# A change to a kernel

A Trainium2 kernel in Tile for eight cores. Each change is traced through the code before it is run; then its result is given, and at the end why.

## The inputs

From the reference program:

~~~python
kernel_name = 'mk_flamingo_gated_d1_seqx_r4_2bcc33'
~~~

The reference program's inputs, by name, type and shape, before any split over the cores:

~~~text
x: bfloat16 [8, 256, 512]
ctx_2048: bfloat16 [8, 256, 512]
mask_Bx1x2048_fk1: bfloat16 [8, 1, 512]
g_xattn: bfloat16 [1]
g_ffn: bfloat16 [1]
L0_xattn_Wq: bfloat16 [256, 256]
L0_xattn_bq: bfloat16 [256]
L0_xattn_Wk: bfloat16 [256, 256]
L0_xattn_bk: bfloat16 [256]
L0_xattn_Wv: bfloat16 [256, 256]
L0_xattn_bv: bfloat16 [256]
L0_ffn_Wr: bfloat16 [32, 512]
L0_ffn_U: bfloat16 [32, 512, 16]
L0_ffn_V: bfloat16 [32, 16, 512]
L0_ffn_attr: bfloat16 [32, 32]
L0_ffn_Wa: bfloat16 [1, 32]
~~~

## The kernel

This version passes the check below.

~~~python
from concourse import bass, mybir
from concourse.libnrt import PhysicalAddress
from concourse.masks import make_identity
from concourse.replica_groups import get_dma_mask_from_physical
import concourse.tile as tile
F32 = mybir.dt.float32
BF16 = mybir.dt.bfloat16
ALU = mybir.AluOpType
ACTF = mybir.ActivationFunctionType
ET = mybir.EngineType
AX = mybir.AxisListType
R8 = ("core_a", "core_b", "hbm")
T = 512
EPS = 1e-5
def input_shard_spec():
    return {
        "x": (R8, None, None),
        "ctx_2048": (R8, None, None),
        "mask_Bx1x2048_fk1": (R8, None, None),
    }
def logical_to_phys(logical, node):
    for k in range(128):
        pa = PhysicalAddress.from_phys(k, node_id=node)
        if pa.to_logical() == logical:
            return pa
    raise AssertionError(logical)
def kernel(tc: tile.TileContext, ins: dict, outs: list) -> None:
    nc = tc.nc
    x_d, c_d, m_d = ins["x"], ins["ctx_2048"], ins["mask_Bx1x2048_fk1"]
    out = outs[0]
    V, G, S, P = nc.vector, nc.gpsimd, nc.scalar, nc.tensor
    FG = [(0, 128), (128, 64), (192, 64)]
    with (
        tc.sbuf_pool(name="const", bufs=1) as cp,
        tc.sbuf_pool(name="work", bufs=2) as wp,
        tc.sbuf_pool(name="epool", bufs=6) as ep,
        tc.psum_pool(name="ps_s", bufs=3) as ps_s,
        tc.psum_pool(name="ps_acc", bufs=1) as ps_acc,
        tc.psum_pool(name="ps_w", bufs=1) as ps_w,
    ):
        x_sb = cp.tile([128, 2, T], BF16, name="x_sb")
        ctx_sb = cp.tile([128, 2, T], BF16, name="ctx_sb")
        w_sb = cp.tile([128, 3, 2, 256], BF16, name="w_sb")
        nc.sync.dma_start(out=x_sb[:, 0], in_=x_d[0, 0:128, :])
        S.dma_start(out=x_sb[:, 1], in_=x_d[0, 128:256, :])
        nc.sync.dma_start(out=w_sb[:, 0], in_=ins["L0_xattn_Wk"].rearrange("(a p) c -> p a c", p=128))
        S.dma_start(out=w_sb[:, 1], in_=ins["L0_xattn_Wq"].rearrange("(a p) c -> p a c", p=128))
        nc.sync.dma_start(out=ctx_sb[:], in_=c_d[0].rearrange("(a p) t -> p a t", p=128))
        S.preload_act_table_set("natural_log_exp_and_others")
        nc.sync.dma_start(out=w_sb[:, 2], in_=ins["L0_xattn_Wv"].rearrange("(a p) c -> p a c", p=128))
        ident = cp.tile([128, 128], BF16, name="ident")
        ones = cp.tile([128, 128], BF16, name="ones")
        bpad = cp.tile([1, 2, 16, 32], BF16, name="bpad")
        wT = cp.tile([128, 2, 2, 16, 32], BF16, name="wT")
        V.memset(bpad[:], 0.0)
        V.memset(ones[:], 1.0)
        V.memset(bpad[:, 0, :, 16:17], 1.0)
        V.memset(bpad[:, 1, :, 17:18], 999424.0)
        V.memset(wT[:], 0.0)
        eps_t = cp.tile([128, 1], F32, name="eps_t")
        V.memset(eps_t[:], EPS)
        ones_t = cp.tile([128, 128], BF16, name="ones_t")
        V.memset(ones_t[:], 1.0 / T)
        mhalf = cp.tile([128, 1], F32, name="mhalf")
        V.memset(mhalf[:], -0.5)
        bvb = cp.tile([128, 256], BF16, name="bvb")
        msk = cp.tile([128, 4], BF16, name="msk")
        gg = cp.tile([128, 2], BF16, name="gg")
        for bi, nm in enumerate(("L0_xattn_bk", "L0_xattn_bq")):
            G.dma_start(out=bpad[:, bi, :, 0:16], in_=ins[nm].rearrange("(o h d) -> o h d", o=1, d=16))
        G.affine_select(ident[:], ones[:], [[-1, 128]], ALU.is_equal, 0.0, base=0, channel_multiplier=1)
        G.dma_start(out=msk[:], in_=m_d[0, 0].rearrange("(p c) -> p c", c=4))
        G.dma_start(out=bvb[:], in_=ins["L0_xattn_bv"].rearrange("(o c) -> o c", o=1).broadcast_to([128, 256]))
        G.dma_start(out=gg[:, 0:1], in_=ins["g_xattn"].rearrange("(o c) -> o c", o=1).broadcast_to([128, 1]))
        G.dma_start(out=gg[:, 1:2], in_=ins["g_ffn"].rearrange("(o c) -> o c", o=1).broadcast_to([128, 1]))
        wr_sb = cp.tile([32, T], BF16, name="wr_sb")
        nc.sync.dma_start(out=wr_sb[:], in_=ins["L0_ffn_Wr"][:, :])
        attr_sb = cp.tile([32, 32], BF16, name="attr_sb")
        nc.sync.dma_start(out=attr_sb[:], in_=ins["L0_ffn_attr"][:, :])
        wa_sb = cp.tile([32, 1], BF16, name="wa_sb")
        nc.sync.dma_start(out=wa_sb[:], in_=ins["L0_ffn_Wa"].rearrange("o a -> a o"))
        xg = []
        for g, (lo, n) in enumerate(FG[0:2]):
            xt = cp.tile([n, T], BF16, name=f"xg{g}")
            nc.sync.dma_start(out=xt[:], in_=x_d[0, lo : lo + n, :])
            xg.append(xt)
        u_sb = cp.tile([128, 32, 64], BF16, name="u_sb")
        nc.sync.dma_start(out=u_sb[:], in_=ins["L0_ffn_U"].rearrange("s (p c) r -> p s (c r)", c=4))
        v_sb = cp.tile([128, 4, T], BF16, name="v_sb")
        for qq in range(4):
            nc.sync.dma_start(
                out=v_sb[32 * qq : 32 * qq + 32],
                in_=ins["L0_ffn_V"].rearrange("s (m q) h -> q s m h", q=4)[qq],
            )
        st = cp.tile([128, 2, V.BN_STATS_DIM], F32, name="st")
        mv = cp.tile([128, 2, 2], F32, name="mv")
        xn = cp.tile([128, 2, T], BF16, name="xn")
        rstd = cp.tile([128, 2], F32, name="rstd")
        wvT = cp.tile([128, 2, 256], BF16, name="wvT")
        bias = cp.tile([128, 8], F32, name="bias")
        kT = cp.tile([128, 4, T], BF16, name="kT")
        qT = cp.tile([128, 4, T], BF16, name="qT")
        vaug = cp.tile([128, 4, 16, 17], BF16, name="vaug")
        def w_half(wi, o, pool, tag, eng):
            pt = pool.tile([128, 2, 128], BF16, name="pt", tag=tag)
            for a in range(2):
                P.transpose(pt[:, a], w_sb[:, wi, o, a * 128 : (a + 1) * 128], ident[:])
            eng(wT[:, wi, :, 8 * o : 8 * o + 8, 0:16], pt[:].rearrange("p a (h d) -> p a h d", d=16))
        def project(i, which, pool, tag, act=False):
            src = ctx_sb if which == 0 else xn
            dst = kT if which == 0 else qT
            pp = pool.tile([128, T], F32, name="pp", tag=tag)
            for a in range(2):
                P.matmul(
                    pp[:],
                    wT[:, which, a].rearrange("p h d -> p (h d)")[:, i * 128 : (i + 1) * 128],
                    src[:, a],
                    start=a == 0,
                    stop=a == 1,
                )
            kq[i, which] = pp
            if act is not None:
                evac_kq(i, which, act)
        kq = {}
        def evac_kq(i, which, act):
            pp = kq.pop((i, which))
            dst = kT if which == 0 else qT
            o = dst[:, i].rearrange("k (c p) -> k c p", c=4)
            r = pp[:].rearrange("k (p c) -> k c p", c=4)
            b = bias[:, 4 * which + i : 4 * which + i + 1]
            if act == "split":
                S.activation(o[:, 0:2], r[:, 0:2], ACTF.Identity, bias=b)
                V.tensor_scalar(o[:, 2:4], r[:, 2:4], b, None, ALU.add)
            elif act:
                S.activation(o, r, ACTF.Identity, bias=b)
            else:
                V.tensor_scalar(o, r, b, None, ALU.add)
        def v_weights(pool, tag):
            pt = pool.tile([128, 2, 256], BF16, name="ptv", tag=tag)
            for a in range(2):
                for o in range(2):
                    P.transpose(pt[:, a, o * 128 : (o + 1) * 128], w_sb[:, 2, o, a * 128 : (a + 1) * 128], ident[:])
            V.tensor_copy(wvT[:], pt[:])
        bvm = cp.tile([128, 4, 256], BF16, name="bvm")
        def project_v():
            pp = ps_s.tile([128, 4, 256], F32, name="ppv", tag="sp")
            for c in range(4):
                for a in range(2):
                    P.matmul(
                        pp[:, c],
                        ctx_sb[:, a].rearrange("k (p c) -> k c p", c=4)[:, c],
                        wvT[:, a],
                        start=a == 0,
                        stop=a == 1,
                    )
            return pp
        def evac_v(pp):
            for c in range(4):
                V.scalar_tensor_tensor(
                    vaug[:, c, :, 0:16],
                    pp[:, c].rearrange("p (h d) -> p h d", d=16),
                    msk[:, c : c + 1],
                    bvm[:, c].rearrange("p (h d) -> p h d", d=16),
                    ALU.mult,
                    ALU.add,
                )
        tg = cp.tile([128, 2], F32, name="tg")
        tmg = cp.tile([128, 4], F32, name="tmg")
        def gates():
            V.tensor_scalar(tg[:], tg[:], 1.0, None, ALU.add)
            V.reciprocal(tg[:], tg[:])
            V.tensor_scalar(tg[:], tg[:], -2.0, 1.0, ALU.mult, ALU.add)
            V.tensor_scalar(tmg[:], msk[:], tg[:, 0:1], None, ALU.mult)
        xc = cp.tile([128, 2, T], BF16, name="xc")
        xcT = cp.tile([128, 4, 256], BF16, name="xcT")
        wrT = cp.tile([128, 4, 32], BF16, name="wrT")
        aw = cp.tile([128, 32], F32, name="aw")
        def prep_x():
            pt = ps_w.tile([128, 2, 4, 128], BF16, name="ptx", tag="w")
            for a in range(2):
                for c in range(4):
                    P.transpose(pt[:, a, c], xc[:, a].rearrange("k (p c) -> k c p", c=4)[:, c], ident[:])
            for a in range(2):
                V.tensor_copy(xcT[:, :, a * 128 : (a + 1) * 128], pt[:, a])
        def prep_router():
            pt = ps_w.tile([128, 5, 32], BF16, name="ptr", tag="w")
            for c in range(4):
                P.transpose(pt[:, c], wr_sb[:].rearrange("k (p c) -> k c p", c=4)[:, c], ident[0:32, 0:32])
            P.transpose(pt[0:32, 4], attr_sb[:], ident[0:32, 0:32])
            V.tensor_copy(wrT[:], pt[:, 0:4])
            atT = cp.tile([32, 32], BF16, name="atT")
            V.tensor_copy(atT[:], pt[0:32, 4])
            war = cp.tile([32, 128], BF16, name="war")
            V.tensor_copy(war[:], wa_sb[:].broadcast_to([32, 128]))
            pz = ps_w.tile([128, 32], F32, name="pz", tag="w")
            P.matmul(pz[:], war[:], atT[:], start=True, stop=True)
            awl = cp.tile([128, 32], F32, name="awl")
            V.tensor_copy(awl[:], pz[:])
            S.activation(aw[:], awl[:], ACTF.Exp, scale=-1.0)
        def router_gate():
            V.tensor_scalar(aw[:], aw[:], 1.0, None, ALU.add)
            V.reciprocal(aw[:], aw[:])
        uc = cp.tile([128, 4, T], BF16, name="uc")
        def prep_u(c):
            V.tensor_copy(
                uc[:, c].rearrange("p (r s) -> p r s", r=16),
                u_sb[:, :, c * 16 : (c + 1) * 16].rearrange("p s r -> p r s"),
            )
        at_t = [cp.tile([128, 4, n], BF16, name=f"at{g}") for g, (lo, n) in enumerate(FG)]
        x2_t = [cp.tile([128, 4, n], BF16, name=f"x2_{g}") for g, (lo, n) in enumerate(FG)]
        xz_t = [cp.tile([128, 4, n], BF16, name=f"xz{g}") for g, (lo, n) in enumerate(FG)]
        sq_t = [cp.tile([128, 4, n], BF16, name=f"sq{g}") for g, (lo, n) in enumerate(FG)]
        GRP = [(0, 0), (0, 64), (1, 0), (2, 0)]
        lands = [cp.tile([n, 8, T], BF16, name=f"land{g}") for g, (lo, n) in enumerate(FG)]
        with tc.collective(
            replica_groups=[list(range(8))], shared_outs=[l[:] for l in lands], sems=3
        ) as cc:
            es = {}
            accs = {}
            def burst(n, hold=False):
                i, c = divmod(n, 4)
                held = None
                for pair in range(2):
                    sp = ps_s.tile([128, 2, T], F32, name="sp", tag="sp")
                    for jj in range(2):
                        j = pair * 2 + jj
                        P.matmul(
                            sp[:, jj],
                            kT[32 * j : 32 * j + 32, i, c * 128 : (c + 1) * 128],
                            qT[32 * j : 32 * j + 32, i, :],
                            start=True,
                            stop=True,
                        )
                    e = ep.tile([128, 2, T], BF16, name="e")
                    es[n, pair] = e
                    def act(e=e, sp=sp):
                        S.activation(e[:], sp[:], ACTF.Exp, scale=0.25)
                    if hold and pair == 1:
                        held = act
                    else:
                        act()
                return held
            def pv(n, pair):
                i, c = divmod(n, 4)
                first = c == 0 and pair == 0
                if first:
                    accs[i] = ps_acc.tile([128, T], F32, name="acc", tag="acc")
                av = accs[i][:, 0:272].rearrange("p (c h e) -> p c h e", c=4, h=4)
                e = es.pop((n, pair))
                for jj in range(2):
                    j = pair * 2 + jj
                    for tcn in range(4):
                        P.matmul(
                            av[:, tcn, j],
                            e[:, jj, tcn * 128 : (tcn + 1) * 128],
                            vaug[:, c, 4 * i + j],
                            start=first and jj == 0 and tcn == 0,
                            stop=pair == 1 and c == 3 and jj == 1 and tcn == 3,
                            skip_group_check=True,
                        )
            def normalise(i, last):
                g, off = GRP[i]
                av = accs[i][:, 0:272].rearrange("p (c h e) -> p c h e", c=4, h=4)
                at, x2 = (t[:, :, off : off + 64] for t in (at_t[g], x2_t[g]))
                r = wp.tile([128, 4, 4], F32, name="r")
                V.tensor_scalar(r[:], av[:, :, :, 16], 1e-36, None, ALU.max)
                V.reciprocal(r[:], r[:])
                V.tensor_tensor(r[:], r[:], tmg[:].unsqueeze(2).broadcast_to([128, 4, 4]), ALU.mult)
                V.tensor_tensor(
                    at.rearrange("p c (h d) -> p c h d", d=16),
                    av[:, :, :, 0:16],
                    r[:].unsqueeze(3).broadcast_to([128, 4, 4, 16]),
                    ALU.mult,
                )
                E = V if last else G
                E.tensor_tensor(x2, at, xcT[:, :, 64 * i : 64 * i + 64], ALU.add)
            def ffn(g):
                lo, n = FG[g]
                last = g == 2
                at, x2, xz, sq = at_t[g], x2_t[g], xz_t[g], sq_t[g]
                def bank(shape, nm):
                    if last:
                        return ps_s.tile(shape, F32, name=nm, tag="sp")
                    return ps_w.tile(shape, F32, name=nm, tag="w")
                def attn_back(dst, start):
                    for c in range(4):
                        P.matmul(
                            dst.rearrange("k (p c) -> k c p", c=4)[:, c], at[:, c], ident[:], start=start and c == 0,
                            stop=not start and c == 3, skip_group_check=True,
                        )
                if last:
                    stt = bank([128, T], "stt")[:]
                    hub = bank([128, T], "hub")[:]
                else:
                    stt = hub = bank([128, T], "stt")[:]
                mean, sc, ss = stt[:, 0:n], stt[0:n, 128:160], stt[0:n, 160:161]
                if n == 64:
                    hu = hub[:, 192:448].rearrange("k (m t) -> k m t", m=4)
                for c in range(4):
                    P.matmul(mean, ones_t[:], at[:, c], start=c == 0, stop=c == 3)
                V.tensor_tensor(xz[:], x2[:], mean.unsqueeze(1).broadcast_to([128, 4, n]), ALU.subtract)
                V.tensor_tensor(sq[:], xz[:], xz[:], ALU.mult)
                if not last:
                    yield
                for c in range(4):
                    P.matmul(sc, xz[:, c], wrT[:, c], start=c == 0, stop=c == 3)
                for c in range(4):
                    P.matmul(ss, sq[:, c], ones_t[:, 0:1], start=c == 0, stop=c == 3)
                if n == 128:
                    scs = wp.tile([n, 33], F32, name=f"scs{g}")
                    V.tensor_copy(scs[:], stt[0:n, 128:161])
                    sc, ss = scs[:, 0:32], scs[:, 32:33]
                def hidden(hu, ms=range(4)):
                    for m in ms:
                        for c in range(4):
                            P.matmul(
                                hu[:, m],
                                uc[:, c, m * 128 : (m + 1) * 128],
                                xz[:, c],
                                start=c == 0,
                                stop=c == 3,
                            )
                if last:
                    hidden(hu)
                rs = wp.tile([n, 1], F32, name=f"rs{g}")
                if last:
                    S.activation(rs[:], ss, ACTF.Ln, bias=eps_t[0:n])
                    S.activation(rs[:], rs[:], ACTF.Exp, scale=-0.5)
                else:
                    var = wp.tile([n, 1], F32, name=f"var{g}")
                    V.tensor_scalar(var[:], ss, EPS, None, ALU.add)
                    G.tensor_tensor(rs[:], var[:], mhalf[0:n], ALU.pow)
                m8 = wp.tile([n, 8], F32, name=f"m8{g}")
                V.max(m8[:], sc)
                d = wp.tile([n, 32], F32, name=f"d{g}")
                V.tensor_scalar(d[:], sc, m8[:, 0:1], None, ALU.subtract)
                p = wp.tile([n, 32], F32, name=f"p{g}")
                z = wp.tile([n, 1], F32, name=f"z{g}")
                S.activation(p[:], d[:], ACTF.Exp, scale=rs[:], accum_out=z[:])
                hus = wp.tile([128, 4, n], BF16, name=f"hus{g}")
                if not last:
                    yield
                    if n == 128:
                        hu = bank([128, 4, n], "hu")[:]
                        hidden(hu, range(2))
                        yield
                        hidden(hu, range(2, 4))
                    else:
                        hidden(hu)
                V.tensor_copy(hus[:], hu)
                if last:
                    gx = hub[:, 448 : 448 + n]
                    xa = ps_acc.tile([n, T], F32, name="xa", tag="acc")[:]
                    P.matmul(xa, ident[:, 64:128], x_sb[:, 1], start=True, stop=False, skip_group_check=True)
                    attn_back(xa, False)
                    xs = wp.tile([n, T], F32, name=f"xs{g}")
                    S.copy(xs[:], xa)
                elif n == 64:
                    yield
                mp = wp.tile([n, 4, 32], BF16, name=f"mp{g}")
                s2 = wp.tile([n, 1], F32, name=f"s2{g}")
                ga = wp.tile([n, 1], F32, name=f"ga{g}")
                junk = wp.tile([n, 32], F32, name=f"junk{g}")
                hg = wp.tile([128, 4, n], BF16, name=f"hg{g}")
                V.scalar_tensor_tensor(
                    mp[:],
                    sc.unsqueeze(1).broadcast_to([n, 4, 32]),
                    m8[:, 1:2],
                    p[:].unsqueeze(1).broadcast_to([n, 4, 32]),
                    ALU.is_ge,
                    ALU.mult,
                    accum_out=s2[:],
                )
                def expand(src):
                    P.matmul(gx, src[:].rearrange("k q s -> k (q s)"), ident[0:n, 0:n], start=True, stop=True)
                    V.tensor_tensor(hg[:], gx.unsqueeze(1).broadcast_to([128, 4, n]), hus[:], ALU.mult)
                if last:
                    expand(mp)
                V.scalar_tensor_tensor(junk[:], mp[:, 0], 4.0, aw[0:n], ALU.mult, ALU.mult, accum_out=ga[:])
                rr = wp.tile([n, 1], F32, name=f"rr{g}")
                co = wp.tile([n, 1], F32, name=f"co{g}")
                rt = wp.tile([n, 1], F32, name=f"rt{g}")
                V.scalar_tensor_tensor(rr[:], z[:], 4e-8, s2[:], ALU.mult, ALU.add)
                V.tensor_tensor(rt[:], rs[:], tg[0:n, 1:2], ALU.mult)
                V.reciprocal(rr[:], rr[:])
                V.tensor_tensor(rt[:], rt[:], rr[:], ALU.mult)
                V.scalar_tensor_tensor(co[:], ga[:], 0.8, rr[:], ALU.mult, ALU.mult)
                V.scalar_tensor_tensor(co[:], co[:], 3.6, rt[:], ALU.add, ALU.mult)
                if not last:
                    mpc = wp.tile([n, 4, 32], BF16, name=f"mpc{g}")
                    V.tensor_scalar(mpc[:], mp[:], co[:], None, ALU.mult)
                    yield
                    gx = bank([128, n], "gx")[:]
                    expand(mpc)
                    yield
                y = bank([n, T], "y")
                yo = wp.tile([n, T], BF16, name=f"yo{g}")
                if not last:
                    attn_back(y[:], True)
                for m in range(4):
                    P.matmul(y[:], hg[:, m], v_sb[:, m], start=last and m == 0, stop=m == 3, skip_group_check=True)
                if last:
                    V.scalar_tensor_tensor(yo[:], y[:], co[:], xs[:], ALU.mult, ALU.add)
                else:
                    V.tensor_tensor(yo[:], y[:], xg[g][:], ALU.add)
                send(g, yo)
            def send(g, yo):
                lo, n = FG[g]
                sem = cc.sems[g]
                for arm in tc.SwitchCoreId([ET.Pool, ET.SP], n=128):
                    base = arm.logical - arm.logical % 8
                    rank = arm.logical % 8
                    pas = [logical_to_phys(base + r, arm.node_id_4) for r in range(8)]
                    masks = [get_dma_mask_from_physical(pa.phys, pas[0].phys) for pa in pas]
                    if rank:
                        cc.remote_dma(
                            lands[g][:, rank],
                            yo[:],
                            remote_sem=sem,
                            pid=pas[0].pnc,
                            routing_id=pas[0].rid,
                            dma_engine_mask=masks[rank],
                        )
                    else:
                        if g == 0:
                            cc.wait_entry_barrier(synchronizes=[l[:] for l in lands])
                        nc.sync.dma_start(out=out[0, lo : lo + n, :], in_=yo[:])
                        cc.wait_inc(sem, sum(bin(m).count("1") for m in masks[1:]), acquire=[lands[g][:]])
                        nc.sync.dma_start(
                            out=out[1:8, lo : lo + n, :].rearrange("b t h -> t b h"), in_=lands[g][:, 1:8]
                        )
            with tc.manual_schedule(engines={ET.PE, ET.DVE, ET.Activation}):
                warm = ps_w.tile([128, T], F32, name="warm", tag="w")
                def warm_up(k):
                    for _ in range(k):
                        P.matmul(warm[:, 0:128], ones[:], ones[:], start=True, stop=True)
                warm_up(26)
                V.bn_stats(st[:, 0], x_sb[:, 0])
                V.bn_stats(st[:, 1], x_sb[:, 1])
                for a in range(2):
                    V.bn_aggr(mv[:, a], st[:, a : a + 1])
                S.activation(rstd[:], mv[:, :, 1], ACTF.Ln, bias=eps_t[:])
                S.activation(rstd[:], rstd[:], ACTF.Exp, scale=-0.5)
                w_half(0, 0, ps_s, "sp", V.tensor_copy)
                w_half(1, 0, ps_s, "sp", S.copy)
                warm_up(4)
                for a in range(2):
                    V.tensor_scalar(xn[:, a], x_sb[:, a], mv[:, a, 0:1], rstd[:, a : a + 1], ALU.subtract, ALU.mult)
                project(0, 0, ps_s, "sp", act=None)
                warm_up(2)
                bps = ps_acc.tile([128, 8], F32, name="bps", tag="acc")
                for n in range(8):
                    P.matmul(
                        bps[:, n : n + 1],
                        bpad[:, n // 4].rearrange("o h d -> o (h d)")[:, (n % 4) * 128 : (n % 4 + 1) * 128],
                        ones[0:1, 0:1],
                        start=True,
                        stop=True,
                    )
                S.copy(bias[:], bps[:])
                evac_kq(0, 0, False)
                project(0, 1, ps_s, "sp", act=True)
                v_weights(ps_w, "w")
                for c in range(4):
                    G.tensor_copy(vaug[:, c, :, 16], msk[:, c : c + 1].broadcast_to([128, 16]))
                    V.tensor_scalar(bvm[:, c], bvb[:], msk[:, c : c + 1], None, ALU.mult)
                burst(0)
                ppv = project_v()
                w_half(0, 1, ps_w, "w", V.tensor_copy)
                w_half(1, 1, ps_acc, "acc", V.tensor_copy)
                evac_v(ppv)
                for a in range(2):
                    V.tensor_scalar(xc[:, a], x_sb[:, a], mv[:, a, 0:1], None, ALU.subtract)
                def dummy(k):
                    wd = ps_w.tile([128, T], F32, name="wd", tag="w")
                    for _ in range(k):
                        P.matmul(wd[:], ident[:], x_sb[:, 0], start=True, stop=True)
                gens = {}
                def step(g):
                    def run():
                        if g not in gens:
                            gens[g] = ffn(g)
                        next(gens[g], None)
                    return run
                def proj(i, w):
                    return lambda: project(i, w, ps_w, "w")
                def u(c):
                    return lambda: prep_u(c)
                def gate_exp():
                    S.activation(tg[:], gg[:], ACTF.Exp, scale=2.0)
                fill = {
                    0: [proj(1, 0), gate_exp],
                    1: [proj(1, 1)],
                    2: [prep_x, gates],
                    3: [lambda: dummy(1), prep_router, u(0), u(1)],
                    4: [proj(2, 0)],
                    5: [proj(2, 1), u(2)],
                    6: [proj(3, 0), router_gate, u(3)],
                    7: [proj(3, 1)],
                    8: [lambda: dummy(2)],
                    9: [step(0), lambda: dummy(1)],
                    10: [step(0)],
                    11: [step(0)],
                    13: [step(1)],
                    14: [step(1)],
                    15: [step(1)],
                }
                late = {8: [step(0)], 9: [step(0)], 10: [step(0)], 12: [step(1)], 13: [step(1)], 14: [step(1)]}
                for n in range(16):
                    held = burst(n + 1, hold=n in (9, 13)) if n < 15 else None
                    edge = n > 0 and n % 4 == 0
                    if edge:
                        pv(n - 1, 1)
                        normalise(n // 4 - 1, False)
                    for f in fill.get(n, []):
                        f()
                    if held:
                        held()
                    if n > 1 and n % 4 == 1:
                        pv(n - 1, 0)
                    if n > 0 and not edge:
                        pv(n - 1, 1)
                    if not edge:
                        pv(n, 0)
                    for f in late.get(n, []):
                        f()
                pv(15, 1)
                normalise(3, True)
                step(2)()
~~~

## The check

Each version is built for the chip and then run in the instruction-level simulator with its race detector on. The run must end, and the outputs must be finite and agree with the reference within bounds. A version can fail by a data race, a semaphore race, a deadlock, NaN or inf, wrong values, a read of memory that it has not written, or a refusal by the build. The simulator fills memory that was never written with NaN and refuses most reads of bytes that still belong to an earlier tile. Tile gives a tile its slot at its first write; tiles of one tag take their slots in the order in which the code first writes them, while other ready work may be reordered; a deadlock over slots is found when the kernel is built.

## Change 1, to the kernel above

~~~diff
--- before.py
+++ after.py
@@ -80,7 +80,7 @@
         wa_sb = cp.tile([32, 1], BF16, name="wa_sb")
         nc.sync.dma_start(out=wa_sb[:], in_=ins["L0_ffn_Wa"].rearrange("o a -> a o"))
         xg = []
-        for g, (lo, n) in enumerate(FG[0:2]):
+        for g, (lo, n) in enumerate(FG[0:1]):
             xt = cp.tile([n, T], BF16, name=f"xg{g}")
             nc.sync.dma_start(out=xt[:], in_=x_d[0, lo : lo + n, :])
             xg.append(xt)
@@ -272,7 +272,7 @@
                     r[:].unsqueeze(3).broadcast_to([128, 4, 4, 16]),
                     ALU.mult,
                 )
-                E = V if last else G
+                E = V if i >= 2 else G
                 E.tensor_tensor(x2, at, xcT[:, :, 64 * i : 64 * i + 64], ALU.add)
             def ffn(g):
                 lo, n = FG[g]
@@ -334,19 +334,18 @@
                 V.max(m8[:], sc)
                 d = wp.tile([n, 32], F32, name=f"d{g}")
                 V.tensor_scalar(d[:], sc, m8[:, 0:1], None, ALU.subtract)
+                if not last:
+                    yield
                 p = wp.tile([n, 32], F32, name=f"p{g}")
                 z = wp.tile([n, 1], F32, name=f"z{g}")
                 S.activation(p[:], d[:], ACTF.Exp, scale=rs[:], accum_out=z[:])
                 hus = wp.tile([128, 4, n], BF16, name=f"hus{g}")
+                if g == 1:
+                    yield
                 if not last:
-                    yield
                     if n == 128:
                         hu = bank([128, 4, n], "hu")[:]
-                        hidden(hu, range(2))
-                        yield
-                        hidden(hu, range(2, 4))
-                    else:
-                        hidden(hu)
+                    hidden(hu)
                 V.tensor_copy(hus[:], hu)
                 if last:
                     gx = hub[:, 448 : 448 + n]
@@ -355,7 +354,7 @@
                     attn_back(xa, False)
                     xs = wp.tile([n, T], F32, name=f"xs{g}")
                     S.copy(xs[:], xa)
-                elif n == 64:
+                elif g == 0:
                     yield
                 mp = wp.tile([n, 4, 32], BF16, name=f"mp{g}")
                 s2 = wp.tile([n, 1], F32, name=f"s2{g}")
@@ -395,12 +394,18 @@
                     yield
                 y = bank([n, T], "y")
                 yo = wp.tile([n, T], BF16, name=f"yo{g}")
-                if not last:
+                if g == 1:
+                    P.matmul(y[:], ident[:, 0:64], x_sb[:, 1], start=True, stop=False, skip_group_check=True)
+                    attn_back(y[:], False)
+                    yield
+                elif g == 0:
                     attn_back(y[:], True)
                 for m in range(4):
                     P.matmul(y[:], hg[:, m], v_sb[:, m], start=last and m == 0, stop=m == 3, skip_group_check=True)
                 if last:
                     V.scalar_tensor_tensor(yo[:], y[:], co[:], xs[:], ALU.mult, ALU.add)
+                elif g == 1:
+                    S.copy(yo[:], y[:])
                 else:
                     V.tensor_tensor(yo[:], y[:], xg[g][:], ALU.add)
                 send(g, yo)
@@ -498,16 +503,19 @@
                     6: [proj(3, 0), router_gate, u(3)],
                     7: [proj(3, 1)],
                     8: [lambda: dummy(2)],
-                    9: [step(0), lambda: dummy(1)],
+                    9: [lambda: dummy(1)],
                     10: [step(0)],
                     11: [step(0)],
+                    12: [step(0)],
                     13: [step(1)],
                     14: [step(1)],
-                    15: [step(1)],
+                    15: [lambda: dummy(2)],
                 }
-                late = {8: [step(0)], 9: [step(0)], 10: [step(0)], 12: [step(1)], 13: [step(1)], 14: [step(1)]}
+                late = {8: [step(0)], 9: [step(0)], 11: [step(0)], 13: [step(1)], 15: [step(1), step(1)]}
                 for n in range(16):
-                    held = burst(n + 1, hold=n in (9, 13)) if n < 15 else None
+                    if n == 14:
+                        step(1)()
+                    held = burst(n + 1, hold=n == 10) if n < 15 else None
                     edge = n > 0 and n % 4 == 0
                     if edge:
                         pv(n - 1, 1)
@@ -525,5 +533,6 @@
                     for f in late.get(n, []):
                         f()
                 pv(15, 1)
+                step(1)()
                 normalise(3, True)
                 step(2)()
~~~

### Trace

1. The hunks in order:
 - `xg` shrinks to one tile, for g=0.
 - `E = V if i >= 2 else G` moves the residual add of i=2 to the Vector engine.
 - In `ffn`, a yield now comes after `d` for g=0 and g=1. Another comes after `hus = wp.tile(...)` for g=1. `hidden` runs in one piece, and the yield after the `hus` copy is now for g=0 rather than n=64.
 - For g=1, `y` is seeded by `ident[:, 0:64]` times `x_sb[:, 1]`, then `attn_back(y[:], False)`, a yield, the four V matmuls and `S.copy(yo[:], y[:])`.
 - `fill`, `late` and `hold` are re-timed, with an extra step(1) before the burst of n=14 and one after `pv(15, 1)`. The PSUM tags touched are "w" (bufs=1), "sp" (bufs=3) and "acc" (bufs=1).

2. PSUM space. An "sp" tile `[128, 2, T]` F32 is 4 KiB, two banks, and three of them take six banks. "acc" takes one bank and "w" takes one, so all eight banks are used. No hunk changes a shape here. Tag "w" therefore has exactly one slot, and two "w" tiles can never be live together.

3. `xg`. Its only remaining reader is `V.tensor_tensor(yo[:], y[:], xg[g][:], ALU.add)`. That sits in the final else, reached with g=0 only: g=2 takes `if last` and g=1 takes `elif g == 1`. Index 0 exists, so this closes.

4. g=1 residual: are the operands legal and the rows right? `ident[:, 0:64]` as the stationary operand selects partitions 0–63 of `x_sb[:, 1]`, which are rows 128–191, and FG[1] is (128, 64). Output `[64, 512]` F32 is one bank. The seed has `start=True`; `attn_back(y[:], False)` has start false everywhere and sets stop at c=3. The V matmuls have `start=last and m == 0`, false, so they accumulate. The PSUM page of the Trainium skill says a matmul without `first_mm` adds where the bit is set; the seed covers all 512 columns, so every column adds. The early stop at c=3 does not end the sum, since that page measured `last_mm` as having no effect, and `skip_group_check=True` is passed. `S.copy` reads PSUM and writes bf16 SBUF, which is legal. Values hold.

5. Residual add for i=2. `x2` and `xcT` are SBUF and bf16, so V may take them. It follows `at` on the same engine, with Tile supplying the semaphore. Closed.

6. Count the segments of `ffn(0)` under the new yields.
 - A: `stt`, mean matmuls, `xz`, `sq`, yield.
 - B: `sc` and `ss` matmuls into `stt`, `V.tensor_copy(scs[:], stt[0:n, 128:161])`, `rs`, `m8`, `d`, yield.
 - C: `p`, `hu`, `hidden`, `hus`, yield.
 - D: `mp` through `mpc`, yield.
 - E: `gx`, `expand`, yield.
 - F: `y`, `send`.

 That is six calls. They come at late 8, late 9, fill 10, fill 11, late 11 and fill 12: six, so the count agrees.

7. Count `ffn(1)`: A; B; C1 (`p`); C2 (`hidden` into `stt`, `hus`, `mp`, `mpc`); E; F1 (seed of `y`); F2. Seven calls: fill 13, late 13, before the burst of 14, fill 14, two at late 15, one after `pv(15, 1)`. The count agrees.

8. Is any "w" tile first written between the first and last access of another? Take g=1 first. `stt` is written at fill 13 (A), and is last read by `mp`, through `sc`, at fill 14 (C2). Between them lie late 13 and the early step of 14, neither with another "w" tile; fill 13 and 14 hold only step(1). At fill 15, `dummy(2)` writes `wd` after `stt` is finished. `gx` and then `y` follow at late 15, each after its predecessor's last access: `gx` is read in `expand`, before `y`. `y` is finished by `S.copy` in F2, and g=2 uses "sp" and "acc". No clash for g=1.

9. The same question for g=0, run by hand.
 - n=8: the edge branch does `pv(7, 1)` and `normalise(1, False)`. `fill[8]` is `dummy(2)`: `wd` takes the "w" slot, is written twice and ends. `late[8]` is `step(0)`, segment A: `stt` takes the slot, its mean matmuls write columns 0:128, and `V.tensor_tensor(xz[:], x2[:], mean...)` reads them. The generator stops at the yield after `sq`.
 - n=9: `burst(10)`, not an edge. `fill[9]` is now `[lambda: dummy(1)]` alone. It creates a new `wd` with tag "w", and `P.matmul(wd[:], ident[:], x_sb[:, 0], ...)` is its first write. Then `pv(8, 0)`, `pv(8, 1)`, `pv(9, 0)`. Only then does `late[9]` call `step(0)`, segment B: `P.matmul(sc, xz[:, c], wrT[:, c], ...)`, where `sc` is `stt[0:n, 128:160]`, followed by the `ss` matmuls and the read into `scs`.

 In the earlier version `fill[9]` was `[step(0), lambda: dummy(1)]`, so segment B ended `stt` before `wd` was written. The order is now the reverse.

10. Follow that. The new `wd` needs the only "w" slot, held by `stt`. `stt` is released after all its accessors, among them the `sc` and `ss` matmuls and the `scs` copy of segment B. Could PE run segment B first and leave `wd` waiting? The body stands under `tc.manual_schedule(engines={ET.PE, ET.DVE, ET.Activation})`, which names PE among the engines whose order is the written one, and there the `wd` matmul precedes the `sc` matmul. So `wd` waits for the release of `stt`, the release waits for the `sc` matmul, and that matmul stands behind `wd` on the same queue. The cycle has no exit, and bufs=1 gives no second slot.

11. Remaining places. `hold=n == 10` delays the Exp of pair 1 of burst 11 until after `fill[10]` (segment C, which writes `hu`). `held()` runs there, and `pv(11, 1)` comes at n=12, so `es` is filled in time. `hu` begins after `scs` has copied `stt`, and is finished by the `hus` copy in the same segment, before `gx` at late 11. `dummy` itself reads only `ident` and `x_sb`, both written long before. `lands` and `cc.sems[g]` are used as before, one send per group, in the order 0, 1, 2. No second fault arises.

12. Weighing. The arithmetic and the generator counts are consistent. The slot cycle at n=9 is met first, while the schedule is built, and does not depend on timing. The one doubt is whether the scheduler may hoist segment B past `wd`, which the manual order on PE speaks against. The forecast is that the build will report a deadlock over the "w" slot.

Verdict before the run: it deadlocks (chance of passing: 4 in 100).

### Result

The version deadlocked.

~~~text
concourse.bass_interp.DeadlockException: Deadlock detected!
Tile wd_629 (needed by I-630, InstMatmult from kernel.py::482) is waiting for a slot of tag 'w' of pool 'ps_w' (bufs=1); all of that tag's slots are held by stt_612.
If the tiles on a line above must be live at the same time, raise bufs= for their tag or give some of them another tag.
Core 0, ins I-632, InstMatmult from kernel.py::253 deadlocked waiting for instruction I-630, InstMatmult from kernel.py::482 to start in instruction I-632
Core 0, ins I-633, InstMatmult from kernel.py::253 deadlocked waiting for instruction I-632, InstMatmult from kernel.py::253 to start in instruction I-633
Core 0, ins I-634, InstMatmult from kernel.py::253 deadlocked waiting for instruction I-632, InstMatmult from kernel.py::253 to start in instruction I-634
Core 0, ins I-636, InstMatmult from kernel.py::253 deadlocked waiting for instruction I-634, InstMatmult from kernels/tile_own_2
~~~

## Trying a fix

Steps 9 and 10 found it: wd_629, first written by I-630 at line 482, is fill[9]'s `dummy(1)`; stt_612 is g=0's `stt`; I-632 at line 253 waits behind I-630. The dummy has to follow segment B, so it moves behind `step(0)` in late[9].

~~~diff
--- before.py
+++ after.py
@@ -504,5 +504,4 @@
                     7: [proj(3, 1)],
                     8: [lambda: dummy(2)],
-                    9: [lambda: dummy(1)],
                     10: [step(0)],
                     11: [step(0)],
@@ -512,5 +511,5 @@
                     15: [lambda: dummy(2)],
                 }
-                late = {8: [step(0)], 9: [step(0)], 11: [step(0)], 13: [step(1)], 15: [step(1), step(1)]}
+                late = {8: [step(0)], 9: [step(0), lambda: dummy(1)], 11: [step(0)], 13: [step(1)], 15: [step(1), step(1)]}
                 for n in range(16):
                     if n == 14:
~~~

Segment B now ends `stt` with the `scs` copy before `wd` is written, and `hu` follows `wd` at fill 10. Tile shapes and step counts stay at six and seven. For g=1, `dummy(2)` comes after `mp` has read `stt`. At most six `e` tiles are live. The remaining risk is a second fault in the re-timed sends or the split sum for g=1; it looks small. Chance of passing: 90 in 100.

The patched version passed the check.

The pass confirms that moving `dummy(1)` behind segment B cures the cycle, though not on a chip, where the patched version was not run. It keeps the re-timed steps. It gives up the filler's place ahead of the `pv` calls of n=9. By the code, `fill[10]` ahead of its `step(0)` would serve as well. The two hunks are one move, and the run tested them together.

## Why change 1 failed

The deciding rule comes from the code (`bufs=1` for `ps_w`, PE named in `tc.manual_schedule`) and from the check's slot rule: a tile takes its slot at its first write, and that write waits until the holder's last accessor is done. Before the change, `fill[9]` was `[step(0), lambda: dummy(1)]`, so `stt` was finished first. The deadlock is found when the kernel is built, so nothing reaches a chip.

The trace in hindsight. The forecast was right, and by the real cause. Steps 9 and 10 decided it, and both hold.

Recounted: `ffn(0)` has five yields and six calls, `ffn(1)` six yields and seven calls, and the pools fill 6 + 1 + 1 banks. The result settles the doubt of step 12: the scheduler did not hoist the second segment past `wd`. The patched version keeps the seeding of step 4, the delayed Exp of step 11, the `dummy(2)` at 8 and the `dummy(2)` at 15 of step 8, so in the simulator none of them failed. Step 10 rested on a reading of `tc.manual_schedule` from its name and arguments; the message bears it out.

To carry over. When a change re-times generator steps or filler work under a manual PE order, list for each tag, in PSUM or SBUF, the first and last access of every tile in the new order. A first write that finds all of the tag's slots held is a build-time deadlock when a later access of the tile whose slot it needs stands behind that write on a queue in manual order, or depends on it. With `bufs=1`, as here, that tile is the one written just before under the tag.
